# A change to a kernel

A Trainium2 kernel in raw Bass for eight cores. Each change is traced through the code before it is run; then its result is given, and at the end why.

## The inputs

From the reference program:

~~~python
kernel_name = 'mk_prb_d1_jaxref_r8_a3f553'
~~~

The reference program's inputs, by name, type and shape, before any split over the cores:

~~~text
L0_attn_hidden_states: float32 [2, 2048, 128]
L0_attn_Wqkv: float32 [128, 384]
L0_attn_bqkv: float32 [384]
L0_attn_Wout: float32 [128, 128]
L0_attn_bout: float32 [128]
L0_ffn_Wqkv: float32 [6, 128, 3072]
L0_ffn_q_scale: float32 [6, 64]
L0_ffn_k_scale: float32 [6, 64]
L0_ffn_Wo: float32 [6, 1024, 128]
L0_ffn_ln_g: float32 [6, 128]
L0_ffn_ln_b: float32 [6, 128]
L0_ffn_W1: float32 [6, 128, 682]
L0_ffn_b1: float32 [6, 682]
L0_ffn_W2: float32 [6, 341, 128]
L0_ffn_b2: float32 [6, 128]
~~~

## The kernel

This version passes the check below. Parts that the changes do not touch are left out, as marked.

~~~python
import math
from collections import namedtuple
from contextlib import ExitStack
import numpy as np
import concourse.bass as bass
from concourse import mybir
P = 128
BATCH, SEQ, D = 2, 2048, 128
DEPTH, HEADS, DH = 6, 16, 64
INNER = HEADS * DH
WIN = 32
WINS = P // WIN
# ... lines 13 to 16 left out
FROWS = [P, P, FF - 2 * P]
NH, NDH, NM = 16, 8, 64
NL = SEQ // NM
PINV_ITERS = 6
PAIRS = NH // 2
# ... lines 22 to 32 left out
BT = SEQ // P
LN_TILES = BT + LOCAL
CHUNK = 4 * P
CHUNKS = SEQ // CHUNK
# ... lines 37 to 44 left out
C_IDENT = C_ROT + 4 * LOCAL * DH
C_DECAY = C_IDENT + P
C_EARLIER = C_DECAY + 1
C_HEAD = C_EARLIER + 1
C_PAIR = C_HEAD + NH
C_MASK = C_PAIR + 2 * NDH
# ... lines 51 to 65 left out
    half = np.arange(0, DH, 2, dtype=np.float32)
# ... lines 67 to 92 left out
def after(eng, sem, n):
    if n >= 0:
        eng.wait_ge(sem, n + 1)
def run_steps(step, n_units, lag, unit, lead=0):
    for s in range(-lead, n_units + lag):
        step(lambda k: unit(s - k) if 0 <= s - k < n_units else None)
# ... lines 99 to 101 left out
def plain_unit(g):
# ... lines 103 to 105 left out
def program(nc, hid, slab, a_wqkv, a_bqkv, a_wout, a_bout, wqkv, q_scale, k_scale, wo, ln_g, ln_b, w1, b1, w2, b2,
# ... lines 107 to 109 left out
    ALU, ACT, AX = mybir.AluOpType, mybir.ActivationFunctionType, mybir.AxisListType
    ctx = ExitStack()
    with ctx:
        def sb(name, shape, dt=fp32, scope=ctx):
            return scope.enter_context(nc.sbuf_tensor(name, shape, dt))
        def sem(name):
            return ctx.enter_context(nc.semaphore(name))
        psum = ctx.enter_context(nc.psum_tensor("psum", [P, 8 * 512], fp32))
        bank = [psum[:, i * 512:(i + 1) * 512] for i in range(8)]
        xa = sb("xa", [P, LOCAL * P + 1])
        att = sb("att", [P, SLAB_TILES, D])
        consts = sb("consts", [P, C_MASK])
        rot = consts[:, C_ROT:C_IDENT].rearrange("p (k t d) -> p k t d", k=4, t=LOCAL)
        ident = consts[:, C_IDENT:C_IDENT + P]
        decay = consts[:, C_DECAY:C_DECAY + 1]
        earlier = consts[:, C_EARLIER:C_EARLIER + 1]
        identb = sb("identb", [P, P], bf16)
# ... lines 127 to 162 left out
        klb = sb("klb", [P, NH, NM])
        yb, yT = sb("yb", [P, P]), sb("yT", [P, P])
        yw = sb("yw", [P, PAIRS, D])
        parity = sb("parity", [P, 2])
        wout2 = sb("wout2", [P, 2, D])
        awout = sb("awout", [P, D])
        with ExitStack() as ny:
            xb = sb("xb", [P, SEQ], scope=ny)
            xq = sb("xq", [P, SLAB], scope=ny)
            xl = sb("xl", [P, NM], scope=ny)
            a_land, a_in = sem("a_land"), sem("a_in")
            aw = sb("aw", [P, 3 * D], scope=ny)
            ab = sb("ab", [P, 3], scope=ny)
# ... lines 176 to 182 stand in the diff
            qlb_hi, qlb_lo = sb("qlb_hi", [P, NH, NM], part, scope=ny), sb("qlb_lo", [P, NH, NM], part, scope=ny)
            zb = sb("zb", [P, PAIRS, 2 * NDH], scope=ny)
            qscale = 1.0 / math.sqrt(NDH)
            a_bias, a_lp, a_ql, a_klo = (sem(n) for n in ("a_bias", "a_lp", "a_ql", "a_klo"))
            a_k_mm, a_kT, a_v_mm, a_vT, a_vtr, a_v = (sem(n) for n in ("a_k_mm", "a_kT", "a_v_mm", "a_vT", "a_vtr", "a_v"))
            a_q, a_qT = sem("a_q"), sem("a_qT")
            Q_PARTS = [slice(i, min(i + CHUNK, SLAB)) for i in range(0, SLAB, CHUNK)]
            with ExitStack() as scope:
                xtok = sb("xtok", [P, LN_TILES, D], scope=scope)
                stats = sb("stats0", [P, LN_TILES, 6], scope=scope)
# ... lines 193 to 198 left out
                x_first, x_zero, s_newton = sem("x_first"), sem("x_zero"), sem("s_newton")
                with nc.Block() as block:
                    @block.sync
                    def _(sp):
                        src = hid.rearrange("(n p) d -> p n d", p=P)
                        sp.dma_start(xtok[:, 0:8, :], src[:, 0:8, :]).then_inc(x_first, 16)
                        sp.dma_start(xtok[:, 8:BT, :], src[:, 8:BT, :]).then_inc(x_in, 16)
                        sp.dma_start(xtok[:, BT:, :], slab.rearrange("(n p) d -> p n d", p=P)).then_inc(x_in, 16)
                        sp.dma_start(consts[:, :], const[:, 0:C_MASK]).then_inc(c_in, 16)
                        sp.dma_start(mask32[:, :], const[:, C_MASK:]).then_inc(m_in, 16)
# ... lines 209 to 230 left out
                        load_w1(sp, 0)
                        load_wo(sp, 0)
                        load_w2(sp, 0)
                        sp.wait_ge(a_in, 64)
                    @block.gpsimd
                    def _(pool):
# ... lines 237 to 242 stand in the diff
                            nc.gpsimd.tensor_tensor(kT_lo[:, c], kT[:, n % 2, :], kT_hi[:, c], ALU.subtract).then_inc(a_klo, 1)
                        pool.wait_ge(a_in, 64)
                        pool.wait_ge(s_init, 3)
                        nc.gpsimd.tensor_tensor(att[:, :, :], att[:, :, :], about[:, :].unsqueeze(1).broadcast_to([P, SLAB_TILES, D]),
                                                ALU.add).then_inc(a_bias, 1)
                    @block.vector
                    def _(dve):
                        mean, var, diff, r, sq = (small[:, k, :] for k in (0, 1, 2, 4, 5))
                        def moments(n):
# ... lines 252 to 256 left out
                            nc.vector.tensor_tensor(mean[:, b], stats[:, b, 1], stats[:, b, 4], ALU.add).then_inc(s_stat, 1)
                            nc.vector.tensor_tensor(diff[:, b], stats[:, b, 1], stats[:, b, 4], ALU.subtract).then_inc(s_stat, 1)
                            nc.vector.tensor_tensor(var[:, b], stats[:, b, 2], stats[:, b, 5], ALU.add).then_inc(s_stat, 1)
                            dve.wait_ge(s_stat, done + 3)
                            nc.vector.tensor_scalar(mean[:, b], mean[:, b], 0.5, None, ALU.mult).then_inc(s_stat, 1)
                            nc.vector.tensor_tensor(diff[:, b], diff[:, b], diff[:, b], ALU.mult).then_inc(s_stat, 1)
                            nc.vector.tensor_scalar(var[:, b], var[:, b], 1.0 / D, EPS, ALU.mult, ALU.add).then_inc(s_stat, 1)
                            dve.wait_ge(s_stat, done + 6)
                            nc.vector.scalar_tensor_tensor(out=var[:, b], in0=diff[:, b], scalar=0.25, in1=var[:, b], op0=ALU.mult,
                                                           op1=ALU.add).then_inc(s_stat, 1)
                        def normalise(n):
# ... lines 268 to 270 left out
                            nc.vector.tensor_tensor(sq[:, b], r[:, b], r[:, b], ALU.mult).then_inc(s_newton, 1)
                            dve.wait_ge(s_newton, 3 * n + 1)
                            nc.vector.scalar_tensor_tensor(out=sq[:, b], in0=sq[:, b], scalar=-0.5, in1=var[:, b], op0=ALU.mult,
                                                           op1=ALU.mult).then_inc(s_newton, 1)
# ... lines 275 to 315 left out
                    def _(act):
                        nc.scalar.preload_act_table_set("natural_log_exp_and_others")
                        for n, (first, end) in enumerate(BATCHES):
# ... lines 319 to 322 left out
                            nc.scalar.activation(small[:, 4, b], small[:, 3, b], ACT.Exp, scale=-0.5).then_inc(s_ln, 1)
                        def put(n):
# ... lines 325 to 327 left out
                            if first < BT:
                                nc.scalar.copy(xb[:, first * P:(first + count) * P], src).then_inc(s_put, 1)
# ... lines 330 to 335 left out
                            nc.scalar.copy(xq[:, q_at:q_at + count * P - skip], src[:, skip:]).then_inc(s_put, 1)
                        act.wait_ge(a_in, 64)
                        def step(at):
                            u = at(0)
                            if u:
                                after(act, a_k_mm, u.g)
                                after(act, a_klo, u.g - 2)
                                nc.scalar.activation(kT[:, u.slot, :], bank[2 + u.slot][:, :], ACT.Identity, bias=ab[:, 1:2])
                                nc.scalar.activation(kT_hi[:, u.n * CHUNK:(u.n + 1) * CHUNK], bank[2 + u.slot][:, :], ACT.Identity,
                                                     bias=ab[:, 1:2]).then_inc(a_kT, 1)
                                after(act, a_v_mm, u.g)
                                after(act, a_vtr, u.g - 2)
                                nc.scalar.activation(vTc[:, u.slot, :], bank[4 + u.slot][:, :], ACT.Identity,
                                                     bias=ab[:, 2:3]).then_inc(a_vT, 1)
# ... lines 350 to 356 stand in the diff
                            step(lambda k: plain_unit(n - 1 - k) if 0 <= n - 1 - k < CHUNKS else None)
                        act.wait_ge(a_land, 2)
                        for k, c in enumerate(Q_PARTS):
                            after(act, a_q, k)
                            nc.scalar.activation(qTa[:, c], bank[k][:, 0:c.stop - c.start], ACT.Identity, scale=qscale, bias=ab[:, 0:1])\
                                .then_inc(a_qT, 1)
                    @block.tensor
                    def _(pe):
                        pe.wait_ge(c_in, 16)
                        def step(at):
                            u = at(0)
                            if u:
                                x = xb[:, u.n * CHUNK:(u.n + 1) * CHUNK]
                                after(pe, s_put, u.n)
                                after(pe, a_kT, u.g - 2)
                                nc.tensor.matmul(bank[2 + u.slot][:, :], aw[:, D:2 * D], x, start=True, stop=True).then_inc(a_k_mm, 1)
                                after(pe, a_vT, u.g - 2)
                                nc.tensor.matmul(bank[4 + u.slot][:, :], aw[:, 2 * D:3 * D], x, start=True, stop=True).then_inc(a_v_mm, 1)
                            u = at(1)
                            if u:
                                after(pe, a_vT, u.g)
                                after(pe, a_v, u.g - 2)
                                for j in range(4):
                                    last = nc.tensor.transpose(bank[6 + u.slot][:, j * P:(j + 1) * P], vTc[:, u.slot, j * P:(j + 1) * P], ident)
                                last.then_inc(a_vtr, 1)
                        for n, (first, count) in enumerate(GROUPS):
# ... lines 383 to 389 left out
                            if n == len(GROUPS) - 1:
# ... lines 391 to 393 left out
                                for k in range(2):
                                    nc.tensor.matmul(bank[2 + 2 * k][:, 0:NM], aw[:, k * D:(k + 1) * D], xl[:, :], start=True, stop=True)\
                                        .then_inc(a_lp, 1)
                            step(lambda k: plain_unit(n - 1 - k) if 0 <= n - 1 - k < CHUNKS else None)
                        pe.wait_ge(s_put, len(GROUPS))
                        for k, c in enumerate(Q_PARTS):
                            nc.tensor.matmul(bank[k][:, 0:c.stop - c.start], aw[:, 0:D], xq[:, c], start=True, stop=True).then_inc(a_q, 1)
            GR, PER = 4, PAIRS // 4
            x2 = sb("x2", [P, GR, PER, NM], scope=ny)
            e2 = sb("e2", [P, PAIRS, NM], scope=ny)
# ... lines 404 to 437 stand in the diff
                            nc.vector.tensor_reduce(m2[:, :], s2, AX.X, ALU.max).then_inc(c_x, 1)
                            dve.wait_ge(c_x, 2)
                            nc.vector.tensor_tensor(e2[:, :, :], s2, m2[:, :].unsqueeze(2).broadcast_to([P, PAIRS, NM]),
                                                    ALU.subtract).then_inc(c_x, 1)
                        def landmarks_norm():
                            dve.wait_ge(c_x, 4)
                            nc.vector.tensor_reduce(d2[:, :], e2[:, :, :], AX.X, ALU.add).then_inc(c_x, 1)
                            dve.wait_ge(c_x, 5)
                            nc.vector.reciprocal(m2[:, :], d2[:, :]).then_inc(c_x, 1)
# ... lines 447 to 583 stand in the diff
                i_v, i_kv, i_kvt, i_kvT, i_t1, i_a, i_t2, i_b, i_t3, i_vn = (
                    sem(n) for n in ("i_v", "i_kv", "i_kvt", "i_kvT", "i_t1", "i_a", "i_t2", "i_b", "i_t3", "i_vn"))
                y_mm_a = sem("y_mm_a")
                with nc.Block() as block:
                    def lane(b):
                        return bank[b][:, 0:PER * NM].rearrange("p (j c) -> p j c", j=PER)
                    def product(out_bank, left_T, right, g):
                        for j in range(PER):
                            for h in range(2):
                                last = nc.tensor.matmul(out_bank[rows(h), j * NM:(j + 1) * NM], left_T[rows(h), g, j, :],
# ... lines 594 to 596 left out
                    def _(pe):
# ... lines 598 to 603 left out
                        for it in range(PINV_ITERS):
                            n = GR * it
                            v = viT if it else x2T
                            for g in range(GR):
                                after(pe, i_v, n + g)
                                product(bank[2 * g], v, x2, g).then_inc(i_kv, 1)
                                product(bank[2 * g + 1], x2, v, g).then_inc(i_kvt, 1)
                            for g in range(GR):
                                after(pe, i_kvT, n + g)
                                after(pe, i_t1, n + g)
                                product(bank[2 * g], kvT, ti, g).then_inc(i_a, 1)
                            for g in range(GR):
                                after(pe, i_t2, n + g)
                                product(bank[2 * g], kvT, ti, g).then_inc(i_b, 1)
                            for g in range(GR):
# ... lines 619 to 624 stand in the diff
                                                        viT[rows(h), m // PER, m % PER, :], zb[rows(h), m, :], start=True, stop=True)
                        last.then_inc(y_mm_a, 1)
                    @block.sync
                    def _(sp):
                        for i in range(STAGES, PIECES):
                            load_wqkv(sp, 0, i)
                    @block.gpsimd
                    def _(pool):
                        for i in range(PIECES):
                            c = slice(i * PIECE, (i + 1) * PIECE)
# ... lines 635 to 637 left out
                            nc.gpsimd.tensor_tensor(wqkv_lo[:, 0, c], stage[:, i % STAGES, :], wqkv_hi[:, 0, c], ALU.subtract).then_inc(w_low, 1)
                        pool.wait_ge(p_in, 16 * N_LOADS)
                        for k in range(4):
                            make_table(0, k)
                        for a in range(2):
# ... lines 643 to 648 stand in the diff
                                for g in range(GR):
                                    after(dve, ready, n + g)
                                    if k == 0:
# ... lines 652 to 657 stand in the diff
                    def _(act):
                        for g in range(GR):
                            after(act, c_xT, g)
                            nc.scalar.copy(x2T[:, g, :, :], lane(2 * g)).then_inc(i_v, 1)
                        for it in range(PINV_ITERS):
                            n = GR * it
# ... lines 664 to 669 stand in the diff
        with ExitStack() as scope:
            def buf(name, shape, dt=fp32):
                return sb(name, shape, dt, scope)
            xs_hi, xs_lo = buf("xs_hi", [P, 2, P], part), buf("xs_lo", [P, 2, P], part)
            sq = buf("sq", [P, 2 * UW])
# ... lines 675 to 698 left out
            d_s, d_max, d_sub, d_e, d_sum, d_rd, d_n, d_tr, d_pT, d_o, d_add = (sem(n) for n in (
# ... lines 700 to 739 left out
            with nc.Block() as block:
                @block.sync
                def _(sp):
                    def step(at):
# ... lines 744 to 777 left out
                def _(pool):
# ... lines 779 to 829 left out
                    def step(at):
                        run(q_normal, at(1))
                        run(k_sine, at(1))
                        run(k_normal, at(1))
                        run(low_and_tables, at(0))
                        run(q_sine, at(0))
                        run(x_low, first_half(at(-1)))
                        run(p_normal, at(2))
# ... lines 838 to 841 left out
                def _(act):
                    def gelu(u):
                        after(act, f2_gate, u.n)
                        after(act, f2_h, u.n - 1)
                        for k in range(FK):
                            last = nc.scalar.activation(ge[0:FROWS[k], k, :], bX[0:FROWS[k], k * P:(k + 1) * P], ACT.Gelu,
                                                        bias=par[0:FROWS[k], u.layer, B_GATE + k:B_GATE + k + 1])
# ... lines 849 to 870 left out
                    def exponent(u):
                        after(act, sub_done, u.g)
                        nc.scalar.activation(e[:, u.half, :, :], e[:, u.half, :, :], ACT.Exp).then_inc(e_ready, 1)
# ... lines 874 to 943 left out
                    def step(at):
                        run(gelu, tile(at(8)))
                        run(w_high_part, at(0))
                        run(k_halo, at(1))
                        run(q_square, at(0))
                        run(exponent, at(2))
                        run(k_square, at(0))
                        run(x_high, first_half(at(-1)))
                        run(q_copy, at(1))
                        run(xn_copy, tile(at(7)))
                        run(p_copy, at(3))
                        run(k_copy, at(1))
                        run(ffn_root, tile(at(6)))
                        run(o_copy, at(4))
                        run(qk_root, at(0))
                        run(v_copy, at(0))
# ... lines 960 to 970 left out
                def _(dve):
# ... lines 972 to 990 left out
                    def maximum(u):
                        after(dve, s_mm, u.g)
                        after(dve, sub_done, u.g - 2)
                        nc.vector.tensor_reduce(sm[:, u.half, :], s_view, AX.X, ALU.max).then_inc(max_done, 1)
# ... lines 995 to 1012 left out
                    def subtract(u):
# ... lines 1014 to 1125 left out
                    def step(at):
                        run(maximum, at(2))
                        run(hidden, tile(at(8)))
                        run(ffn_moments, tile(at(6)))
                        run(ffn_aggregate, tile(at(6)))
                        run(subtract, at(2))
                        run(ffn_normal, tile(at(7)))
                        run(ffn_variance, tile(at(6)))
                        run(ffn_add, tile(at(8)))
                        run(q_rotate, at(0))
                        run(squares, at(0))
                        run(denominators, at(2))
                        run(attention_add, tile(at(5)))
                        run(reciprocals, at(2))
                        run(guard, at(0))
                        run(k_rotate, at(0))
                        newton(at(0), tile(at(6)))
# ... lines 1143 to 1159 left out
                def _(pe):
# ... lines 1161 to 1186 left out
                    def scores(u):
                        after(pe, qb_ready, u.g)
                        after(pe, kb_ready, u.g)
                        after(pe, sub_done, u.g - 1)
                        nc.tensor.matmul(bS[:, :], identb[:, :], mask[:, 0 if u.t == HALO_TILES else 1, :], start=True, stop=True)
                        for c in range(UP):
                            for w in range(WINS):
                                i = ((c // 2 * 2 + w // 2) * 2 + c % 2) * 2 * WIN
                                for a in range(2):
                                    at_row = (w % 2 * 2 + a) * WIN
                                    last = nc.tensor.matmul(
                                        bS[at_row:at_row + WIN, i:i + 2 * WIN], qb[rows(a), c, w * WIN:(w + 1) * WIN],
                                        kb[rows(a), u.half, c, w * WIN:w * WIN + 2 * WIN], start=False, stop=True, skip_group_check=True)
                        last.then_inc(s_mm, 1)
# ... lines 1201 to 1248 left out
                    def weighted(u):
# ... lines 1250 to 1257 left out
                        by_pair = bO[:, :].rearrange("p (a x w q) -> p a x w q", a=2, x=2, w=WINS)
# ... lines 1259 to 1316 left out
                    def step(at):
                        run(k_turn, at(2))
                        run(v_project, at(1))
                        run(gate, tile(at(8)))
                        run(scores, at(2))
                        run(value, tile(at(8)))
                        run(x_turn, tile(at(6)))
                        run(k_project, at(0))
                        run(q_project, at(0))
                        run(ffn_out, tile(at(8)))
                        run(p_turn, at(3))
                        run(xn_turn, tile(at(7)))
                        run(q_turn, at(1))
                        run(weighted, at(4))
                        run(project_out, at(5))
# ... lines 1332 to 1358 left out
    for core in range(CORES):
        batch, end = x[core // PER_BATCH], ENDS[core % PER_BATCH]
        start = end - SLAB - HALO_TILES * P
        before = np.zeros((max(-start, 0), D), x.dtype)
# ... lines 1363 to 1371 left out
    for core in range(CORES):
# ... lines 1373 to 1376 left out
~~~

## The check

Each version is built for the chip and then run in the instruction-level simulator with its race detector on. The run must end, and the outputs must be finite and agree with the reference within bounds. A version can fail by a data race, a semaphore race, a deadlock, NaN or inf, wrong values, a read of memory that it has not written, or a refusal by the build. The simulator fills memory that was never written with NaN and refuses most reads of bytes that still belong to an earlier tile.

## Change 1, to the kernel above

~~~diff
--- before.py
+++ after.py
@@ -176,7 +176,7 @@
             about = sb("about", [P, D], scope=ny)
             kT = sb("kT_a", [P, 2, CHUNK], scope=ny)
             kT_hi, kT_lo = sb("kT_hi", [P, SEQ], part, scope=ny), sb("kT_lo", [P, SEQ], part, scope=ny)
-            vt = sb("vt_a", [P, BT, D], scope=ny)
+            vt = sb("vt_a", [P, BT, PAIRS, 32], scope=ny)
             vTc = sb("vTc", [P, 2, CHUNK], scope=ny)
             ql, kl = sb("ql", [P, NM], scope=ny), sb("kl", [P, NM], scope=ny)
             qlb = sb("qlb", [P, NH, NM], scope=ny)
@@ -237,6 +237,7 @@
                         nc.gpsimd.memset(xa[64:P, 0:1], 0.0).then_inc(x_zero, 1)
                         pool.wait_ge(x_zero, 1)
                         nc.gpsimd.memset(par[:, :, :], 0.0).then_inc(f_par, 1)
+                        nc.gpsimd.memset(vt[:, :, :, 2 * NDH:], 1.0)
                         for n in range(CHUNKS):
                             after(pool, a_kT, n)
                             c = slice(n * CHUNK, (n + 1) * CHUNK)
@@ -350,7 +351,8 @@
                             u = at(1)
                             if u:
                                 after(act, a_vtr, u.g)
-                                nc.scalar.copy(vt[:, u.n * 4:u.n * 4 + 4, :], bank[6 + u.slot][:, :].rearrange("p (a c) -> p a c", a=4))\
+                                nc.scalar.copy(vt[:, u.n * 4:u.n * 4 + 4, :, 0:2 * NDH],
+                                               bank[6 + u.slot][:, :].rearrange("p (a n d) -> p a n d", a=4, n=PAIRS))\
                                     .then_inc(a_v, 1)
                         for n in range(len(GROUPS)):
                             put(n)
@@ -404,34 +406,58 @@
             m2, d2 = sb("m2", [P, PAIRS], scope=ny), sb("d2", [P, PAIRS], scope=ny)
             idc = sb("idc", [P, 3, NM], scope=ny)
             c_s, c_x = sem("c_s"), sem("c_x")
+            nmz = sb("nmz", [P, CHUNKS, 2, P], bf16, scope=ny)
+            negative = nmz[:, :, :, :].rearrange("p c s (g z) -> p g s c z", z=32)[:, :, :, :, 0]
+            zall = sb("zall", [P, CHUNKS, PAIRS, 32], scope=ny)
+            zm, rz, fz = sb("zm", [P, PAIRS], scope=ny), sb("rz", [P, PAIRS], scope=ny), sb("fz", [P, CHUNKS, PAIRS], scope=ny)
+            zsum = sb("zsum", [P, PAIRS, 2 * NDH + 1], scope=ny)
+            z_w, z_f, z_done = sem("z_w"), sem("z_f"), sem("z_done")
             with ExitStack() as inner:
-                p3 = sb("p3", [P, 2, SEQ], scope=inner)
-                p3T = sb("p3T", [P, 2, CHUNK], scope=inner)
-                nmx, nm2 = sb("nmx", [P, 2], scope=inner), sb("nm2", [P, 2, 2], scope=inner)
-                sum3, sum1, rsum3 = (sb("sum3", [P, 2, 2], scope=inner), sb("sum1", [P, 2], scope=inner),
-                                     sb("rsum3", [P, 2], scope=inner))
-                s3 = [psum[:, 0:SEQ // 2], psum[:, SEQ // 2:SEQ]]
-                zT = sb("zT", [P, 2, P], scope=inner)
+                ones, zero = sb("ones", [P, P], bf16, scope=inner), sb("zero", [P, P], bf16, scope=inner)
+                nT = sb("nT", [P, 2, 2 * P], bf16, scope=inner)
+                eT = sb("eT", [P, 2, 2, CHUNK], scope=inner)
+                zs = sb("zs", [P, 2 * P], scope=inner)
                 pick = sb("pick", [P, 2, 2 * NDH], scope=inner)
-                b_s, b_half, b_max, b_e, b_sum, b_rs, b_z, b_tr, b_u, b_zT, b_ztr, b_pick = (
-                    sem(n) for n in ("b_s", "b_half", "b_max", "b_e", "b_sum", "b_rs", "b_z", "b_tr", "b_u", "b_zT", "b_ztr", "b_pick"))
-                b_pT_act, b_pT_dve = sem("b_pT_act"), sem("b_pT_dve")
+                b_pick, b_parity = sem("b_pick"), sem("b_parity")
+                r_s, r_max, n_zero, n_tr, n_row = (sem(n) for n in ("r_s", "r_max", "n_zero", "n_tr", "n_row"))
+                t_s, t_e, t_z, z_c, z_tr, z_s = (sem(n) for n in ("t_s", "t_e", "t_z", "z_c", "z_tr", "z_s"))
+                ROUNDS = 4 * CHUNKS
+                def unit_of(k):
+                    n = k // 2
+                    return n // 4, n % 4 // 2, 2 * (n % 2) + k % 2
+                def row_bank(k):
+                    return bank[(0, 1, 3, 4, 5, 6)[k]] if k < 6 else bank[k % 2]
+                def z_bank(c):
+                    return bank[2 if c % 2 else 7]
                 with nc.Block() as block:
                     @block.gpsimd
                     def _(pool):
+                        nc.gpsimd.memset(nmz[:, :, :, :], 0.0)
+                        nc.gpsimd.memset(zero[:, :], 0.0)
+                        nc.gpsimd.memset(ones[:, :], 1.0).then_inc(n_zero, 1)
+                        pool.wait_ge(n_zero, 1)
                         for k, v in enumerate((7.0, 15.0, 13.0)):
                             for h in range(2):
                                 last = nc.gpsimd.tensor_scalar(idc[rows(h), k, :], ident[rows(h), rows(h)], v, None, ALU.mult)
                         last.then_inc(c_x, 1)
+                        pool.wait_ge(c_x, 1)
+                        nc.gpsimd.tensor_tensor(klb[:, :, :], kl[:, :].unsqueeze(1).broadcast_to([P, NH, NM]),
+                                                consts[:, C_HEAD:C_HEAD + NH].unsqueeze(2).broadcast_to([P, NH, NM]), ALU.mult)
                     @block.vector
                     def _(dve):
-                        s2 = bank[7][:, 0:PAIRS * NM].rearrange("p (n m) -> p n m", m=NM)
-                        nc.vector.tensor_reduce(pick[:, :, :], ident.rearrange("p (g a c) -> p a c g", g=4, a=2), AX.X, ALU.add)\
-                            .then_inc(b_pick, 1)
-                        dve.wait_ge(b_pick, 1)
-                        nc.vector.tensor_reduce(parity[:, :], pick[:, :, :], AX.X, ALU.add)
-                        nc.vector.tensor_tensor(klb[:, :, :], kl[:, :].unsqueeze(1).broadcast_to([P, NH, NM]),
-                                                consts[:, C_HEAD:C_HEAD + NH].unsqueeze(2).broadcast_to([P, NH, NM]), ALU.mult)
+                        s2 = bank[2][:, 0:PAIRS * NM].rearrange("p (n m) -> p n m", m=NM)
+                        def maximum(k):
+                            c, s, g = unit_of(k)
+                            after(dve, r_s, k)
+                            nc.vector.tensor_reduce(nmz[:, c, s, 32 * g:32 * g + 1], row_bank(k)[:, :], AX.X, ALU.max, negate=True)\
+                                .then_inc(r_max, 1)
+                        def row_copy(c):
+                            after(dve, n_tr, c)
+                            nc.vector.tensor_copy(nT[:, c % 2, :], z_bank(c)[:, 2 * P:4 * P]).then_inc(n_row, 1)
+                        def z_copy(c):
+                            after(dve, t_z, 4 * c + 3)
+                            after(dve, z_tr, c - 1)
+                            nc.vector.tensor_copy(zs[:, :], z_bank(c)[:, 0:2 * P]).then_inc(z_c, 1)
                         def landmarks_max():
                             dve.wait_ge(c_x, 1)
                             dve.wait_ge(c_s, 1)
@@ -447,137 +473,132 @@
                             dve.wait_ge(c_x, 6)
                             nc.vector.tensor_tensor(x2[:, :, :, :].rearrange("p g j c -> p (g j) c"), e2[:, :, :],
                                                     m2[:, :].unsqueeze(2).broadcast_to([P, PAIRS, NM]), ALU.mult).then_inc(c_x, 1)
-                        def step(at):
-                            u = at(0)
-                            if u:
-                                after(dve, b_max, u.g - 2)
-                                for h in range(2):
-                                    after(dve, b_s, 2 * u.g + h)
-                                    nc.vector.tensor_reduce(nm2[:, u.slot, h:h + 1], s3[h], AX.X, ALU.max, negate=True).then_inc(b_half, 1)
-                                after(dve, b_half, 2 * u.g + 1)
-                                after(dve, b_e, 2 * (u.g - 2) + 1)
-                                nc.vector.tensor_tensor(nmx[:, u.slot:u.slot + 1], nm2[:, u.slot, 0:1], nm2[:, u.slot, 1:2],
-                                                        ALU.min).then_inc(b_max, 1)
-                                if u.g == 0:
-                                    landmarks_max()
-                                if u.g == 1:
-                                    landmarks_norm()
-                            u = at(1)
-                            if u:
-                                after(dve, b_tr, 4 * u.g + 3)
-                                after(dve, b_u, 4 * u.g + 1)
-                                nc.vector.tensor_copy(p3T[:, 1, :], bank[5][:, :]).then_inc(b_pT_dve, 1)
-                                after(dve, b_u, 4 * u.g + 3)
-                                after(dve, b_ztr, u.g - 2)
-                                nc.vector.tensor_copy(zT[:, u.slot, :], bank[6][:, 0:P]).then_inc(b_zT, 1)
-                            u = at(2)
-                            if u:
-                                after(dve, b_rs, u.g)
-                                after(dve, b_ztr, u.g)
-                                nc.vector.scalar_tensor_tensor(
-                                    out=zb[:, u.n, :], in0=bank[7][:, 0:2 * NDH],
-                                    scalar=rsum3[:, u.slot:u.slot + 1], in1=consts[:, C_PAIR:C_MASK], op0=ALU.mult,
-                                    op1=ALU.mult).then_inc(b_z, 1)
-                            u = at(0)
-                            if u:
-                                after(dve, b_e, 2 * u.g + 1)
-                                after(dve, b_rs, u.g - 2)
-                                nc.vector.tensor_tensor(sum1[:, u.slot:u.slot + 1], sum3[:, u.slot, 0:1], sum3[:, u.slot, 1:2], ALU.add)\
-                                    .then_inc(b_sum, 1)
-                                after(dve, b_sum, u.g)
-                                after(dve, b_z, u.g - 2)
-                                nc.vector.reciprocal(rsum3[:, u.slot:u.slot + 1], sum1[:, u.slot:u.slot + 1]).then_inc(b_rs, 1)
-                        run_steps(step, PAIRS, 2, plain_unit)
+                        dve.wait_ge(n_zero, 1)
+                        for k in range(8):
+                            maximum(k)
+                        row_copy(0)
+                        maximum(8)
+                        maximum(9)
+                        landmarks_max()
+                        for h in range(ROUNDS):
+                            if h % 4 == 3 and h // 4 + 1 < CHUNKS:
+                                row_copy(h // 4 + 1)
+                            for k in (2 * h + 10, 2 * h + 11):
+                                if k < 2 * ROUNDS:
+                                    maximum(k)
+                            if h % 4 == 0 and h >= 4:
+                                z_copy(h // 4 - 1)
+                            if h == 1:
+                                landmarks_norm()
+                            if h == 2:
+                                nc.vector.tensor_reduce(pick[:, :, :], ident.rearrange("p (g a c) -> p a c g", g=4, a=2), AX.X, ALU.add)\
+                                    .then_inc(b_pick, 1)
+                                dve.wait_ge(b_pick, 1)
+                                nc.vector.tensor_reduce(parity[:, :], pick[:, :, :], AX.X, ALU.add)
+                        z_copy(CHUNKS - 1)
                     @block.scalar
                     def _(act):
-                        def step(at):
-                            u = at(1)
-                            if u:
-                                for j in range(3):
-                                    after(act, b_tr, 4 * u.g + j)
-                                    after(act, b_u, 4 * u.g + j - 2)
-                                    nc.scalar.copy(p3T[:, j % 2, :], bank[4 + j % 2][:, :]).then_inc(b_pT_act, 1)
-                            u = at(0)
-                            if u:
-                                after(act, b_max, u.g)
-                                after(act, b_tr, 4 * (u.g - 2) + 3)
-                                after(act, b_sum, u.g - 2)
-                                for h in range(2):
-                                    nc.scalar.activation(p3[:, u.slot, h * SEQ // 2:(h + 1) * SEQ // 2], s3[h], ACT.Exp,
-                                                         bias=nmx[:, u.slot:u.slot + 1],
-                                                         accum_out=sum3[:, u.slot, h:h + 1]).then_inc(b_e, 1)
-                                if u.g == 0:
-                                    act.wait_ge(c_x, 3)
-                                    nc.scalar.activation(e2[:, :, :], e2[:, :, :], ACT.Exp).then_inc(c_x, 1)
-                        run_steps(step, PAIRS, 2, plain_unit)
+                        def exponent(h):
+                            after(act, t_s, h)
+                            after(act, t_z, h - 2)
+                            b = 3 + 2 * (h % 2)
+                            nc.scalar.activation(eT[:, h % 2, :, :], psum[:, b * 512:(b + 2) * 512].rearrange("p (i k) -> p i k", i=2), ACT.Exp)\
+                                .then_inc(t_e, 1)
+                        def z_store(c):
+                            after(act, z_tr, c)
+                            nc.scalar.copy(zall[:, c, :, :], z_bank(c)[:, 2 * P:4 * P].rearrange("p (n d) -> p n d", d=32)).then_inc(z_s, 1)
+                        for h in range(ROUNDS):
+                            exponent(h)
+                            if h == 0:
+                                act.wait_ge(c_x, 3)
+                                nc.scalar.activation(e2[:, :, :], e2[:, :, :], ACT.Exp).then_inc(c_x, 1)
+                            if h % 4 == 2 and h >= 6:
+                                z_store((h - 6) // 4)
+                        z_store(CHUNKS - 1)
                     @block.tensor
                     def _(pe):
-                        def scores(u, half):
-                            after(pe, b_e, 2 * (u.g - 1) + half)
-                            q_hi, q_lo = (q[:, 2 * u.n:2 * u.n + 2, :].rearrange("p h m -> p (h m)") for q in (qlb_hi, qlb_lo))
-                            for c in (2 * half, 2 * half + 1):
-                                k = slice(c * CHUNK, (c + 1) * CHUNK)
-                                nc.tensor.matmul(bank[c][:, :], q_hi, kT_hi[:, k], start=True, stop=False)
-                                nc.tensor.matmul(bank[c][:, :], q_hi, kT_lo[:, k], start=False, stop=False)
-                                last = nc.tensor.matmul(bank[c][:, :], q_lo, kT_hi[:, k], start=False, stop=True)
-                            last.then_inc(b_s, 1)
-                        def transposes(u, j):
-                            after(pe, b_e, 2 * u.g + j // 2)
-                            if j == 0:
-                                after(pe, b_pT_act, 3 * (u.g - 1) + 2)
-                            elif j == 1:
-                                after(pe, b_pT_dve, u.g - 1)
-                            else:
-                                after(pe, b_pT_act, 3 * u.g + j - 2)
-                            for i in range(4):
-                                last = nc.tensor.transpose(bank[4 + j % 2][:, i * P:(i + 1) * P],
-                                                           p3[:, u.slot, (4 * j + i) * P:(4 * j + i + 1) * P], ident)
-                            last.then_inc(b_tr, 1)
-                        def products(u, j):
-                            if j < 3:
-                                after(pe, b_pT_act, 3 * u.g + j)
-                            else:
-                                after(pe, b_pT_dve, u.g)
-                            for i in range(4):
-                                last = nc.tensor.matmul(
-                                    bank[6][32 * i:32 * i + 32, 0:P], vt[:, 4 * j + i, u.n // 2 * 32:u.n // 2 * 32 + 32],
-                                    p3T[:, j % 2, i * P:(i + 1) * P], start=(j == 0), stop=(j == 3))
-                            last.then_inc(b_u, 1)
-                        def step(at):
-                            u = at(0)
-                            if u:
-                                scores(u, 0)
-                            u = at(1)
-                            if u:
-                                transposes(u, 0)
-                                transposes(u, 1)
-                            u = at(0)
-                            if u:
-                                scores(u, 1)
-                                if u.g == 0:
-                                    for c in range(PAIRS):
-                                        last = nc.tensor.matmul(bank[7][:, c * NM:(c + 1) * NM],
-                                                                qlb[:, 2 * c:2 * c + 2, :].rearrange("p h m -> p (h m)"),
-                                                                kl[:, :], start=True, stop=True)
-                                    last.then_inc(c_s, 1)
-                            u = at(2)
-                            if u:
-                                after(pe, b_zT, u.g)
-                                after(pe, b_z, u.g - 1)
+                        def by_rows(k, n):
+                            c, s, g = unit_of(k)
+                            r, p = slice(32 * g, 32 * g + 32), 2 * g + s
+                            if n == 0:
+                                after(pe, r_max, k - 2 if k >= 8 else k - 6)
+                            q, kk = (qlb_hi, kT_hi) if n == 0 else (qlb_hi, kT_lo) if n == 1 else (qlb_lo, kT_hi)
+                            return nc.tensor.matmul(row_bank(k)[:, :], q[r, 2 * p:2 * p + 2, :].rearrange("p h m -> p (h m)"),
+                                                    kk[r, c * CHUNK:(c + 1) * CHUNK], start=(n == 0), stop=(n == 2))
+                        def by_keys(h, i, n):
+                            c, g = h // 4, 2 * (h % 2) + i
+                            r, out = slice(32 * g, 32 * g + 32), bank[3 + g]
+                            if n == 0:
+                                after(pe, n_row, c)
+                                after(pe, t_e, h - 2)
+                                return nc.tensor.matmul(out[:, :].rearrange("p (a m) -> p a m", a=2), ones[r, :],
+                                                        nT[r, c % 2, :].unsqueeze(1).broadcast_to([32, 2, 2 * P]), start=True, stop=True)
+                            a, n = (n - 1) // 3, (n - 1) % 3
+                            t = 4 * c + 2 * (h % 4 // 2) + a
+                            q, kk = (qlb_hi, kT_hi) if n == 0 else (qlb_lo, kT_hi) if n == 1 else (qlb_hi, kT_lo)
+                            return nc.tensor.matmul(out[:, a * 2 * P:(a + 1) * 2 * P], kk[r, t * P:(t + 1) * P],
+                                                    q[r, 4 * g:4 * g + 4, :].rearrange("p h m -> p (h m)"), start=False, stop=(n == 2), skip_group_check=True)
+                        def products(h):
+                            c, half = h // 4, h % 2
+                            after(pe, t_e, h)
+                            for a in range(2):
+                                t = 4 * c + 2 * (h % 4 // 2) + a
+                                for i in range(2):
+                                    for s in range(2):
+                                        n = 2 * i + s
+                                        last = nc.tensor.matmul(
+                                            z_bank(c)[32 * n:32 * n + 32, half * P:(half + 1) * P], vt[:, t, 4 * half + n, :],
+                                            eT[:, h % 2, i, a * 2 * P + s * P:a * 2 * P + (s + 1) * P],
+                                            start=False, stop=True, skip_group_check=True)
+                            last.then_inc(t_z, 1)
+                        def rows_turn(c):
+                            after(pe, r_max, 8 * c + 7)
+                            after(pe, z_s, c - 2)
+                            if c == 1:
                                 pe.wait_ge(c_x, 3)
-                                pe.wait_ge(b_pick, 1)
-                                nc.tensor.matmul(bank[7][:, 0:2 * NDH], zT[:, u.slot, :], pick[:, u.n % 2, :], start=True, stop=True)\
-                                    .then_inc(b_ztr, 1)
-                            u = at(1)
-                            if u:
-                                after(pe, b_zT, u.g - 1)
-                                products(u, 0)
-                                transposes(u, 2)
-                                products(u, 1)
-                                transposes(u, 3)
-                                products(u, 2)
-                                products(u, 3)
-                        run_steps(step, PAIRS, 2, plain_unit)
+                            for s in range(2):
+                                last = nc.tensor.matmul(z_bank(c)[:, (2 + s) * P:(3 + s) * P], nmz[:, c, s, :], identb[:, :], start=True, stop=True)
+                            last.then_inc(n_tr, 1)
+                            nc.tensor.matmul(z_bank(c)[:, 0:2 * P], zero[:, :], nmz[:, c, :, :].rearrange("p s c -> p (s c)"), start=True, stop=True)
+                        def z_turn(c):
+                            after(pe, z_c, c)
+                            for half in range(2):
+                                last = nc.tensor.transpose(z_bank(c)[:, (2 + half) * P:(3 + half) * P], zs[:, half * P:(half + 1) * P], ident)
+                            last.then_inc(z_tr, 1)
+                        def landmark_scores():
+                            for n in range(PAIRS):
+                                last = nc.tensor.matmul(bank[2][:, n * NM:(n + 1) * NM],
+                                                        qlb[:, 2 * n:2 * n + 2, :].rearrange("p h m -> p (h m)"), kl[:, :], start=True, stop=True)
+                            last.then_inc(c_s, 1)
+                        pe.wait_ge(n_zero, 1)
+                        for q in range(5):
+                            for n in range(3):
+                                for i in range(2):
+                                    last = by_rows(2 * q + i, n)
+                                    if n == 2:
+                                        last.then_inc(r_s, 1)
+                            if q == 2:
+                                landmark_scores()
+                        rows_turn(0)
+                        for h in range(ROUNDS):
+                            for n in range(7):
+                                for i in range(2):
+                                    last = by_keys(h, i, n)
+                                if n == 6:
+                                    last.then_inc(t_s, 1)
+                                if n in (0, 1, 3) and h + 5 < ROUNDS:
+                                    for i in range(2):
+                                        last = by_rows(2 * h + 10 + i, (0, 1, 3).index(n))
+                                        if n == 3:
+                                            last.then_inc(r_s, 1)
+                            if h % 4 == 3 and h // 4 + 1 < CHUNKS:
+                                rows_turn(h // 4 + 1)
+                            if h:
+                                products(h - 1)
+                            if h % 4 == 1 and h >= 5:
+                                z_turn((h - 5) // 4)
+                        products(ROUNDS - 1)
+                        z_turn(CHUNKS - 1)
             with ExitStack() as inner:
                 x2T, viT, kvT, ti = (sb(n, [P, GR, PER, NM], scope=inner) for n in ("x2T", "viT", "kvT", "ti"))
                 c_xT = sem("c_xT")
@@ -619,6 +640,7 @@
                                 after(pe, i_t3, n + g)
                                 product(bank[2 * g + 1], ti, v, g).then_inc(i_vn, 1)
                         after(pe, i_v, GR * PINV_ITERS + GR - 1)
+                        pe.wait_ge(z_done, 1)
                         for m in range(PAIRS):
                             for h in range(2):
                                 last = nc.tensor.matmul(bank[0][rows(h), m * 2 * NDH:(m + 1) * 2 * NDH],
@@ -643,6 +665,33 @@
                             nc.gpsimd.tensor_scalar(wout2[:, a, :], awout[:, :], parity[:, a:a + 1], None, ALU.mult)
                     @block.vector
                     def _(dve):
+                        def combine(n):
+                            by_pair = zall[:, :, :, :].rearrange("p c n d -> p (c n) d")[:, :, 0:2 * NDH + 1]
+                            if n == 0:
+                                nc.vector.tensor_reduce(zm[:, :], negative[:, :, :, :], AX.X, ALU.min).then_inc(z_w, 1)
+                                dve.wait_ge(z_w, 1)
+                                nc.vector.tensor_tensor(fz[:, :, :].rearrange("p c (g s) -> p g s c", s=2),
+                                                        zm[:, :].rearrange("p (g s) -> p g s", s=2).unsqueeze(3).broadcast_to([P, 4, 2, CHUNKS]),
+                                                        negative[:, :, :, :], ALU.subtract).then_inc(z_w, 1)
+                            elif n == 1:
+                                dve.wait_ge(z_f, 1)
+                                nc.vector.tensor_tensor(by_pair, by_pair, fz[:, :, :].rearrange("p c n -> p (c n)").unsqueeze(2)
+                                                        .broadcast_to([P, CHUNKS * PAIRS, 2 * NDH + 1]), ALU.mult).then_inc(z_w, 1)
+                            elif n == 2:
+                                dve.wait_ge(z_w, 3)
+                                nc.vector.tensor_reduce(zsum[:, :, :], zall[:, :, :, :].rearrange("p c n d -> p n d c")[:, :, 0:2 * NDH + 1, :],
+                                                        AX.X, ALU.add).then_inc(z_w, 1)
+                            elif n == 3:
+                                dve.wait_ge(z_w, 4)
+                                nc.vector.reciprocal(rz[:, :], zsum[:, :, 2 * NDH]).then_inc(z_w, 1)
+                                dve.wait_ge(z_w, 5)
+                                nc.vector.tensor_tensor(zsum[:, :, 0:2 * NDH], zsum[:, :, 0:2 * NDH],
+                                                        rz[:, :].unsqueeze(2).broadcast_to([P, PAIRS, 2 * NDH]), ALU.mult).then_inc(z_w, 1)
+                            elif n == 4:
+                                dve.wait_ge(z_w, 6)
+                                nc.vector.tensor_tensor(zb[:, :, :], zsum[:, :, 0:2 * NDH],
+                                                        consts[:, C_PAIR:C_MASK].unsqueeze(1).broadcast_to([P, PAIRS, 2 * NDH]),
+                                                        ALU.mult).then_inc(z_done, 1)
                         for it in range(PINV_ITERS):
                             n = GR * it
                             for k, (ready, done) in enumerate(((i_kv, i_t1), (i_a, i_t2), (i_b, i_t3))):
@@ -652,6 +701,7 @@
                                         after(dve, i_vn, n + g - GR)
                                     nc.vector.tensor_tensor(ti[:, g, :, :], idc[:, k, :].unsqueeze(1).broadcast_to([P, PER, NM]),
                                                             lane(2 * g), ALU.subtract).then_inc(done, 1)
+                                combine(3 * it + k)
                         dve.wait_ge(y_mm_a, 1)
                         nc.vector.tensor_copy(yb[:, :], bank[0][:, 0:PAIRS * 2 * NDH])
                     @block.scalar
@@ -664,6 +714,9 @@
                             for g in range(GR):
                                 after(act, i_kvt, n + g)
                                 nc.scalar.copy(kvT[:, g, :, :], lane(2 * g + 1)).then_inc(i_kvT, 1)
+                            if it == 0:
+                                act.wait_ge(z_w, 2)
+                                nc.scalar.activation(fz[:, :, :], fz[:, :, :], ACT.Exp).then_inc(z_f, 1)
                             for g in range(GR):
                                 after(act, i_vn, n + g)
                                 nc.scalar.mul(viT[:, g, :, :], lane(2 * g + 1), 0.25).then_inc(i_v, 1)
~~~

### Trace

1. Hunks in order.
 - `vt` becomes [P, 16, 8, 32] with PAIRS=8; only columns 0:16 of each pair are data.
 - Pool memsets `vt[..., 16:]` to 1.0.
 - The ACT copy writes `vt[..., 0:16]`.
 - New SBUF: `nmz`, `zall`, `zm`, `rz`, `fz`, `zsum`, `ones`, `zero`, `nT`, `eT`, `zs`. New semaphores: `b_parity`, `r_*`, `n_*`, `t_*`, `z_*`. `klb` moves to Pool.
 - DVE, ACT and PE loops are replaced by 16 rounds. Row scores use banks 0, 1, 3–6; key scores use banks 3–6; z and transposes use banks 7 and 2; landmark scores use bank 2.
 - The next block gains PE `z_done`, DVE `combine`, and an ACT Exp on `fz`.

2. `vt`. Are all 32 columns written before PE reads them? ACT fills 0:16 and Pool fills 16:32, disjoint bytes. PE reads them in the next `nc.Block`. Column 16 is the ones column, so output row 16 of each group becomes the softmax denominator.

3. Pool start. `nmz`, `zero` and `ones` are memset, with `n_zero` incremented on the last. Each Q7 core takes its instructions in order and the last completes only when all cores finish, so DVE and PE waiting on `n_zero` see all three. `klb` needs `kl` and `consts` from earlier blocks. `parity` still follows `b_pick`.

4. `by_rows`, k=0: c=0, s=0, g=0, partitions 0:32, pair 0. k=3: n=1, g=3, partitions 96:128, pair 6. Heads 4g..4g+3 of 8 dims each fill rows 32g..32g+31, so K=32 holds the masked head data. The Trainium skill (TensorE) allows row starts of 0/32/64/96. Banks: k=0..5 use 0,1,3,4,5,6; k=6 uses bank 0 after maximum 0 (`k - 6`); k=8 uses bank 0 after maximum 6 (`k - 2`); k=31 uses bank 1 after maximum 29. Interleaved pairs sit in different banks, so the two row tiles of a pair never share one.

5. Landmarks. PE writes bank 2 at q=2. DVE waits `c_s` and `c_x` 1, raising `c_x` to 3; ACT makes 4; `landmarks_norm` at h=1 takes 5, 6, 7. `rows_turn(1)` waits `c_x` 3 before reusing bank 2. DVE's reads of it have ended by then.

6. `rows_turn(0)` and its reader. PE waits `r_max` ≥ 8, then two matmuls write bank 7 columns 256:512, the second carrying `last.then_inc(n_tr, 1)`. The next PE instruction is
 `nc.tensor.matmul(z_bank(c)[:, 0:2 * P], zero[:, :], ...)`, writing bank 7 columns 0:256 on all 128 partitions.
 DVE runs `after(dve, n_tr, c)` and then `tensor_copy(nT[...], z_bank(c)[:, 2 * P:4 * P])`, reading bank 7 on all partitions.
 Does anything order the zero matmul with that copy? The increment precedes the zero matmul, so DVE is released without it. PE waits for `n_row` only in `by_keys`, after issuing the zero matmul. Neither direction is closed. The columns are disjoint, but the Trainium skill's PSUM page says that a TensorE write and a VectorE read in one bank and quadrant collide, at disjoint columns too, and tells authors to guard by bank. With N=256 the matmul still streams about when DVE starts. The same happens for c=1 in bank 2, c=2 in bank 7 and c=3 in bank 2.

7. The other z-bank uses, for comparison. `products(4c)` waits `t_e`, which follows `t_s`, which follows `n_row`, so they come after the copy. `z_copy` waits `t_z` ≥ 4c+4, and the next write to that bank, `z_turn`, waits `z_c`. `z_store` waits `z_tr`, and `rows_turn(c+2)` waits `z_s` through `after(pe, z_s, c - 2)`. All these are ordered; only the zero matmul is loose.

8. Accumulation bits. The zero matmul clears bank bits and sets columns 0:256 to zero, so `start=False` products add. By-key banks start with the ones matmul over 512 columns, and scores then add to it. Bank 3+g always has row group g.

9. Deadlock. `rows_turn(1)` at PE h=3 needs `r_max` 16: DVE has issued maxima 0..9 before its loop and 10..15 in h=0..2, then `row_copy(1)` at h=3 before 16. `by_keys(4)` needs `n_row` 2, which that copy gives. `z_turn(0)` at h=5 needs `z_copy(0)`, run at DVE h=4 after `products(3)` at PE h=4. `rows_turn(2)` at h=7 needs `z_store(0)` from ACT h=6, whose `t_z` comes at PE h=5. Last trips: maximum 31 at h=10, `z_turn(3)`, `z_copy(3)` and `z_store(3)` after the loops. No cycle appears.

10. Values. `nmz` column 32g holds −max in bf16; the other columns are zero, so 32-row ones matmuls spread exactly that value. `exp(s − m_c)` uses the rounded m_c, and `fz = exp(zm − negative)` uses the same one, so rounding cancels. Products use pair 4·half+n, matching eT's (i, s). The transpose gives columns 32n+d, matching `zall`.

11. `combine`. `z_w` goes 1, 2, then 3 after `z_f`, 4, 5, 6, and finally `z_done`. ACT's wait on `z_w` 2 follows all four `i_kvT` of it=0, so DVE's k=0 pass is not held by it. PE's `z_done` precedes the read of `zb`.

12. Builder. `negative` has three free dimensions, within three-dimensional patterns. `zm` is [P,8] against a reduced [P,4,2], with equal counts; the Trainium skill does not say whether this is refused. The max into bf16 accumulates nothing by addition.

13. Weighing. Arithmetic, counts and slot reuse hold. The one open place is step 6: the zero matmul and `row_copy` touch the same bank and all quadrants with no wait between them, in each of four chunks. If the detector judged only overlapping bytes, the disjoint columns would let it through; that and the reduce shape are the residual doubts. The forecast is a PSUM bank conflict, first met at c=0.

Verdict before the run: it fails with a data race (chance of passing: 40 in 100).

### Result

The version failed with a data race.

~~~text
PsumBankConflict: PSUM bank conflict (core 0): DVE READ(psum) and the earlier PE WRITE(psum) both use PSUM bank 7, partitions 0-31, and nothing orders them: the earlier instruction is PE instruction #91 and engine DVE is only synchronized with PE instructions through #90.
Prior Instruction I-589 :  PE Matmult out=[dt.float32@psum_set+3584:[[4096, 128], [1, 256]]] in=[dt.bfloat16@nmz_set:[[1024, 128], [1, 256]], dt.bfloat16@zero_set:[[128, 128], [1, 128]]] start_tensor_calc=True stop_tensor_calc=True tile_size=(128, 128) tile_position=(0, 0) 
Current Instruction I-403 : DVE TensorCopy wait:S[n_tr]>=1 out=[dt.bfloat16@nT_set:[[512, 128], [1, 256]]] in=[dt.float32@psum_set+3840:[[4096, 128], [1, 256]]]  update:S[n_row]++1
~~~

## Trying a fix

Step 6 found this fault: PE #91 is the zero matmul into bank 7, and `n_tr` covers DVE only through #90, the second matmul of `rows_turn(0)`. A repair must release `row_copy` after the zero matmul; moving the increment there serves every chunk.

~~~diff
--- before.py
+++ after.py
@@ -559,6 +559,6 @@
                             for s in range(2):
                                 last = nc.tensor.matmul(z_bank(c)[:, (2 + s) * P:(3 + s) * P], nmz[:, c, s, :], identb[:, :], start=True, stop=True)
-                            last.then_inc(n_tr, 1)
-                            nc.tensor.matmul(z_bank(c)[:, 0:2 * P], zero[:, :], nmz[:, c, :, :].rearrange("p s c -> p (s c)"), start=True, stop=True)
+                            nc.tensor.matmul(z_bank(c)[:, 0:2 * P], zero[:, :], nmz[:, c, :, :].rearrange("p s c -> p (s c)"), start=True, stop=True)\
+                                .then_inc(n_tr, 1)
                         def z_turn(c):
                             after(pe, z_c, c)
~~~

Matmuls complete in program order, so `n_tr` on the zero matmul covers all three writes before `row_copy` reads the bank. The count stays one per chunk, the zero matmul waits for nothing new, and its place after the `start=True` matmuls keeps the written-bits as designed. The remaining risk is a second fault hidden behind the first: the shapes and accuracy of `combine`, or an order in the next block. The printed waits there appear complete. Chance of passing: 85 in 100.

The patched version passed the check.

The run confirms that with `n_tr` on the zero matmul no bank conflict is left in any chunk, and that `combine` builds and its values agree; the patched version was not run on a chip. The patch cures the fault. It gives up only the overlap of the zero matmul with `row_copy`, which was the fault itself. The moved increment in `rows_turn` serves all four chunks. The sentence that a repair must release `row_copy` after the zero matmul is too strict: a PE wait for `n_row` placed before the zero matmul would order the same two instructions; that was not run.

## Why change 1 failed

The deciding rule is the Trainium skill's PSUM page: guard by bank × quadrant, not by address. In the block that change 1 rewrites, three increments that released a reader sat before the change on the last matmul into the bank that PE issued before it waited for that reader: `b_tr` on the last transpose, `b_u` on the last product, `c_s` on the last landmark score.

A chip is exposed too: the PSUM page says such a collision is not arbitrated, raises `PSUM_COLLISION` and mostly gives the reader wrong data. Whether these two instructions overlap in time was not run.

The trace in hindsight. The forecast was right, decided by step 6, which named the exact pair and the first bank.

Step 8 is false where it says "Bank 3+g always has row group g": that holds for key scores only. Row scores put k=2, with g=2, in bank 3, and k=4, with g=0, in bank 5; `r_max` and `n_row` order those uses.

Step 9 is incomplete at `z_store(0)`: the `t_z` it places at PE h=5 is the one that `exponent(6)` waits for, and `z_store(0)` itself waits for `z_tr`, from `z_turn(0)`, also at PE h=5.

Step 6's remark that the matmul "still streams about when DVE starts" is a timing guess.

The first result settles that the detector judges by bank, despite disjoint columns. The pass of the patched version settles the `zm` reduce shape of step 12.

To carry over. When an added PE write goes into a PSUM bank that another engine is being released to read, check that the semaphore increment sits on the last write to that bank and its quadrants that PE issues before it waits for the reader, or on a later PE matmul, even when the columns differ. A wait for the reader before the added write serves as well.
